# A change to a kernel

A Trainium2 kernel in Tile for eight cores. Each change is traced through the code before it is run; then its result is given, and at the end why.

## The inputs

From the reference program:

~~~python
kernel_name = 'mk_decoder_postln_d1_seqx_r4_3c0ffb'
~~~

The reference program's inputs, by name, type and shape, before any split over the cores:

~~~text
x: bfloat16 [16, 512, 256]
ctx_512: bfloat16 [16, 64, 128]
L0_attn_pre_norm_w: bfloat16 [256]
L0_attn_in_proj_w: bfloat16 [768, 256]
L0_attn_short_w: bfloat16 [768, 1, 3]
L0_attn_short_b: bfloat16 [768]
L0_attn_log_poles: bfloat16 [256, 16, 1]
L0_attn_residues: bfloat16 [256, 16]
L0_attn_D_skip: bfloat16 [256]
L0_attn_out_proj_w: bfloat16 [256, 256]
L0_attn_post_norm_w: bfloat16 [256]
L0_attn_l1_w: bfloat16 [672, 256]
L0_attn_l2_w: bfloat16 [672, 256]
L0_attn_l3_w: bfloat16 [256, 672]
L0_xattn_Wk: bfloat16 [256, 256]
L0_xattn_bk: bfloat16 [256]
L0_xattn_Wq: bfloat16 [256, 256]
L0_xattn_bq: bfloat16 [256]
L0_xattn_Wv: bfloat16 [256, 256]
L0_xattn_bv: bfloat16 [256]
L0_xattn_Wck: bfloat16 [128, 256]
L0_xattn_bck: bfloat16 [256]
L0_xattn_Wcq: bfloat16 [256, 256]
L0_xattn_bcq: bfloat16 [256]
L0_xattn_Wcv: bfloat16 [128, 256]
L0_xattn_bcv: bfloat16 [256]
L0_xattn_Wp: bfloat16 [256, 256]
L0_xattn_bp: bfloat16 [256]
L0_ffn_U1: bfloat16 [256, 64]
L0_ffn_V1: bfloat16 [64, 1024]
L0_ffn_b1: bfloat16 [1024]
L0_ffn_U2: bfloat16 [1024, 64]
L0_ffn_V2: bfloat16 [64, 256]
L0_ffn_b2: bfloat16 [256]
~~~

## The kernel

This version passes the check below. Parts that the changes do not touch are left out, as marked.

~~~python
from contextlib import ExitStack
import concourse.bass as bass
import concourse.tile as tile
from concourse import mybir
from concourse.libnrt import (
    PhysicalAddress,
    get_dma_mask_from_physical,
    logical_to_physical_core_id,
)
BF = mybir.dt.bfloat16
F32 = mybir.dt.float32
I32 = mybir.dt.int32
ACTF = mybir.ActivationFunctionType
ALU = mybir.AluOpType
AX = mybir.AxisListType
POOL = mybir.EngineType.Pool
BY = ((), (1, 3))
R_LO, R_HI = 1e-25, 1e25
def input_shard_spec():
    ax = ("core_a", "core_b", "hbm")
    return {"x": (ax, None, None), "ctx_512": (ax, None, None)}
class Kern:
    def __init__(self, tc, ins, outs):
        self.tc, self.nc, self.ins, self.outs = tc, tc.nc, ins, outs
        self.ev = 0
        self.forced = None
    def order(self, cur, prev):
        if prev is not None:
            self.tc.add_manual_dep(
                cur.ins,
                prev.ins.name,
                mybir.DependencyInfo(mybir.DependencyClass.NoSync, mybir.DependencyReason.DATA),
                reason="psum bank group order",
            )
    def mm(self, chain, out, lhsT, rhs, start, stop, **kw):
        i = self.nc.tensor.matmul(out, lhsT=lhsT, rhs=rhs, start=start, stop=stop, **kw)
        return self.link(chain, i)
    def link(self, chain, i):
        self.order(i, chain[0])
        if self.forced is not None:
            if self.forced[0] is not chain[0]:
                self.order(i, self.forced[0])
            self.forced[0] = i
        chain[0] = i
        return i
    def tr(self, chain, out, in_, ident):
        i = self.nc.tensor.transpose(out, in_, ident)
        return self.link(chain, i)
    def evict(self, out, in_, scale=None):
        nc = self.nc
        self.ev += 1
# ... lines 52 to 61 left out
def kernel(tc, ins, outs):
    nc = tc.nc
    K = Kern(tc, ins, outs)
    order, mm, tr, evict = K.order, K.mm, K.tr, K.evict
    out = outs[0]
    V, A, P = nc.vector, nc.scalar, nc.gpsimd
    L = "L0_attn_"
    X = "L0_xattn_"
    Fp = "L0_ffn_"
    with ExitStack() as es:
        cst = es.enter_context(tc.tile_pool(name="cst", bufs=1))
        wk = es.enter_context(tc.tile_pool(name="wk", bufs=2))
        dram = es.enter_context(tc.tile_pool(name="dram", bufs=1, space=bass.MemoryType.DRAM))
        ps = es.enter_context(tc.tile_pool(name="ps", bufs=4, space=bass.MemoryType.PSUM))
        def C(shape, dt, name):
            return cst.tile(shape, dt, name=name)
        es1 = ExitStack()
        p1 = es1.enter_context(tc.tile_pool(name="p1", bufs=1))
        def C1(shape, dt, name, tag=None):
            return p1.tile(shape, dt, name=name, tag=tag or name)
        ident = C([128, 128], BF, "ident")
        P.memset(ident[:], 1.0)
        P.affine_select(out=ident[:], in_=ident[:], pattern=[[-1, 128]], compare_op=ALU.is_equal,
                        fill=0.0, base=0, channel_multiplier=1)
# ... lines 86 to 102 left out
        def load_x(b):
            nc.sync.dma_start(out=xs[b][:], in_=ins["x"][b].rearrange("(j p) c -> p j c", p=128))
# ... lines 105 to 150 left out
        hmask = C([128, 8], F32, "hmask")
# ... lines 152 to 155 left out
        last = {}
        def rsqrt(dst, src, mul, eps, n):
            t = wk.tile([128, 4], F32, tag="rsq", name="rsq", bufs=4)
            last["rsq"] = V.tensor_scalar(t[:, :n], src, mul, eps, op0=ALU.mult, op1=ALU.add)
            return P.tensor_tensor(dst, t[:, :n], nhalf[:, :n], op=ALU.pow)
        ptv = ps.tile([128, 26], BF, tag="mm", name="ptv")
        ch = [None]
# ... lines 163 to 168 left out
        def sw(k, m):
            return vA[:, 6 * k + m : 6 * k + m + 1]
        def sb(m):
            return vA[:, 18 + m : 19 + m]
        xnT = C1([128, 2, 2, 514], BF, "xnT")
        V.memset(xnT[:, :, :, 0:2], 0.0)
        for b in range(2):
            rstd = wk.tile([128, 4], F32, tag="rstd", name="rstd", bufs=4)
            ss = wk.tile([128, 4], F32, tag="ss", name="ss", bufs=4)
            junk = wk.tile([128, 256], BF, tag="junk", name="junk")
            for j in range(4):
                if j < 2:
                    A.activation(junk[:], xs[b][:, j, :], ACTF.Square, accum_out=ss[:, j : j + 1])
                else:
                    st = wk.tile([128, 6], F32, tag="st", name="st", bufs=4)
                    mv = wk.tile([128, 2], F32, tag="mv1", name="mv", bufs=4)
                    V.bn_stats(st[:], xs[b][:, j, :])
                    V.bn_aggr(mv[:], st[:])
                    m2 = wk.tile([128, 1], F32, tag="m2", name="m2", bufs=4)
# ... lines 188 to 190 left out
            xn = wk.tile([128, 4, 256], BF, tag="xn", name="xn")
            for j in range(4):
                xlast = V.tensor_scalar(xn[:, j, :], xs[b][:, j, :], rstd[:, j : j + 1], None, op0=ALU.mult)
            pt = ps.tile([128, 2, 512], BF, tag="mm", name="pt")
# ... lines 195 to 203 left out
        for i, m in enumerate(taps):
            for k in range(3):
                V.tensor_scalar(diag[:, i, k, :], ident[:], sw(k, m), None, op0=ALU.mult)
            for k in range(2):
                pt = ps.tile([128, 384], F32, tag="mm", name="ptw")
# ... lines 209 to 211 left out
        for k in range(2):
            pt = ps.tile([128, 512], BF, tag="mm", name="ptw")
# ... lines 214 to 217 left out
        ptb = ps.tile([128, 24], BF, tag="mm", name="ptb")
        tr([None], ptb[:], vrB[:], ident[0:24, 0:24])
        vB = C([128, 24], F32, "vB")
# ... lines 221 to 242 left out
        HP = dram.tile([4, 64, 64], BF, name="HP")
# ... lines 244 to 250 left out
        W = {}
# ... lines 252 to 284 left out
        EC = C1([128, 32, 32], F32, "EC")
# ... lines 286 to 297 left out
        U = C1([128, 2, 32, 2, 16], BF, "U")
        def proj1(m, b):
            pz = ps.tile([128, 512], F32, tag="big" if m >= 2 else "mm", name="pz", bufs=2 if m >= 2 else 4)
            ch = [None]
            for k in range(2):
                mm(ch, pz[:], inT[:, k, 128 * m : 128 * m + 128], xnT[:, k, b, 2:514], k == 0, k == 1)
            return pz
        def proj3(i, b, tag, bufs):
            pz = ps.tile([128, 512], F32, tag=tag, name="pz", bufs=bufs)
            ch = [None]
            for k in range(2):
                for t in range(3):
                    mm(ch, pz[:], inT3[:, k, i, 128 * t : 128 * t + 128], xnT[:, k, b, t : t + 512],
                       k == 0 and t == 0, k == 1 and t == 2)
            return pz
        for b in range(2):
            for h in (1, 0):
                pz = proj3(h, b, "mm", 4)
                v = wk.tile([128, 512], BF, tag="v", name="v")
                alast = A.activation(v[:], pz[:], ACTF.Identity, bias=sb(4 + h))
                m = 2 + h
                a = wk.tile([128, 512], BF, tag="xv", name="a")
# ... lines 320 to 330 left out
        for b in range(2):
            for h in range(2):
# ... lines 333 to 335 left out
                for k in (1, 0):
                    s = 2 - k
                    tk = wk.tile([128, 512], BF, tag="tk", name="tk", bufs=4)
# ... lines 339 to 341 left out
        kcm = C([128, 2, 2, 4, 2, 64], BF, "kcm")
        Vc = C([128, 2, 8, 34], BF, "Vc")
        row0 = C([128, 256], BF, "row0")
        achain = [tlast]
        def actf(*args, **kw):
            i = A.activation(*args, **kw)
            order(i, achain[0])
            achain[0] = i
        kfs = []
        def mask_keys():
            for g in range(2):
                for i in range(8):
                    V.tensor_scalar(kcm[:, :, g, i // 2, i % 2, :], kfs[g][:], hmask[:, i : i + 1], None, op0=ALU.mult)
        def cross_kv():
            pt = ps.tile([128, 128], BF, tag="mm", name="ptw")
# ... lines 357 to 359 left out
            for g in range(2):
                pk = ps.tile([128, 2, 64], F32, tag="mm", name="pk")
                mm([None], pk[:].rearrange("p b t -> p (b t)"), W["Wck"][:, 128 * g : 128 * g + 128],
                   ctxT[:, :, 0, :], True, True)
                kf = wk.tile([128, 2, 64], BF, tag="kf", name="kf")
# ... lines 365 to 369 left out
            for b in range(2):
                pv = ps.tile([128, 8, 2, 16], F32, tag="mm", name="pvc")
# ... lines 372 to 379 left out
            pb = ps.tile([128, 256], F32, tag="mm", name="pb")
# ... lines 381 to 385 left out
        def table(func):
            actf(dummy[:], nhalf[:, 0:1], func)
        SB = C1([128, 32, 2, 16], BF, "SB")
        SBm = [C1([128, 32, 2, 16], BF, f"SBm{h}") for h in range(2)]
        for d0 in range(2):
            pS = ps.tile([128, 16, 32], F32, tag="mm", name="pS")
# ... lines 392 to 406 left out
        for h in range(2):
            pY = ps.tile([128, 32, 2, 16], F32, tag="big", name="pY", bufs=2)
# ... lines 409 to 415 left out
        pt = ps.tile([128, 2, 256], BF, tag="mm", name="ptw")
        ch = [None]
# ... lines 418 to 427 left out
        for b in range(2):
            ycs = []
            for h in range(2):
                yc = wk.tile([128, 512], F32, tag="yc", name="yc")
# ... lines 432 to 446 left out
        for i in range(2):
            t = C([128, 2, 672], BF, f"lT{i}")
            for k in range(2):
                pt = ps.tile([128, 672], BF, tag="mm", name="ptw")
# ... lines 451 to 456 left out
        at = es.enter_context(tc.tile_pool(name="at", bufs=2, reuse_waits="tile"))
        fin = C([128, 2, 4, 256], BF, "fin")
        every = C([128, 7, 2, 4, 256], BF, "every")
        Vaug = C([128, 2, 4, 16, 17], BF, "Vaug")
        P.memset(Vaug[:, :, :, :, 16:17], 1.0)
        def layer_norm(pr, dst, act=False, after=None):
            mv = wk.tile([128, 2, 2], F32, tag="mv", name="mv", bufs=4)
            for i in range(2):
                st = wk.tile([128, 6], F32, tag="st", name="st", bufs=4)
                order(V.bn_stats(st[:], pr[i][:]), after)
                V.bn_aggr(mv[:, i, :], st[:])
            rstd = wk.tile([128, 2], F32, tag="lrstd", name="lrstd", bufs=4)
            rl = rsqrt(rstd[:], mv[:, :, 1], 1.0, 1e-5, 2)
            if act:
                nm = wk.tile([128, 1], F32, tag="nm", name="nm", bufs=4)
                V.tensor_scalar(nm[:], mv[:, 1, 0:1], rstd[:, 1:2], -1.0, op0=ALU.mult, op1=ALU.mult)
                A.activation(dst[:, 1, :], pr[1][:], ACTF.Identity, scale=rstd[:, 1:2], bias=nm[:])
            for i in range(1 if act else 2):
                V.tensor_scalar(dst[:, i, :], pr[i][:], mv[:, i, 0:1], rstd[:, i : i + 1],
                                op0=ALU.subtract, op1=ALU.mult)
            return rl
        def half_transposed(t, src, hf):
            pt = ps.tile([128, 2, 256], BF, tag="mm", name="pt")
            ch = [None]
            for k in range(2):
                for i in range(2):
                    tr(ch, pt[:, k, 128 * i : 128 * i + 128], src[:, 2 * hf + i, 128 * k : 128 * k + 128], ident[:])
            d = t[:, :, 256 * hf : 256 * hf + 256]
            if hf:
                V.tensor_copy(d, pt[:])
            else:
                A.copy(d, pt[:])
        x1s = []
        Rs = [C([128, 2, 4, 4, 4], F32, f"R{b}") for b in range(2)]
        base = C([128, 1], F32, "base")
        P.memset(base[:], 2.718281828459045)
        onec = C([128, 1], BF, "onec")
        P.memset(onec[:], 1.0)
        att = {}
        flags = {}
        def check_range(b):
            r = Rs[b][:].rearrange("p a b c d -> p (a b c d)")
            c1 = wk.tile([128, 128], F32, tag="c1", name="c1", bufs=1)
            V.tensor_scalar(c1[:], r, R_HI, None, op0=ALU.is_le)
            c2 = wk.tile([128, 128], F32, tag="c2", name="c2", bufs=1)
            V.scalar_tensor_tensor(c2[:], r, R_LO, c1[:], op0=ALU.is_ge, op1=ALU.mult)
            cnt = wk.tile([128, 1], F32, tag="cnt", name="cnt")
            V.tensor_reduce(cnt[:], c2[:], axis=AX.X, op=ALU.add)
            cb = wk.tile([128, 1], BF, tag="cb", name="cb")
            V.tensor_copy(cb[:], cnt[:])
            pc = ps.tile([1, 1], F32, tag="mm", name="pc")
            mm([None], pc[:], cb[:], onec[:], True, True)
            fl = C([1, 1], I32, f"flag{b}")
            V.tensor_scalar(fl[:], pc[:], -1.0, 16384.0, op0=ALU.mult, op1=ALU.add)
            flags[b] = fl
        def safe_attention(b, tag):
            qT, cqT, ys, yc, yaT = att[b]
            xT = x1s[b][0]
            if tag == "ht":
                t = [at.tile([128, 8, 256], BF, tag="ht", name="fb") for _ in range(2)]
                bufs = [t[i][:, 4 * j : 4 * j + 4, :].rearrange("p a b -> p (a b)") for i in range(2) for j in range(2)]
            else:
                bufs = [at.tile([128, 1024], BF, tag="PT", name="fb", bufs=8)[:] for _ in range(4)]
# ... lines 520 to 522 left out
            m = wk.tile([128, 8], F32, tag="fm", name="fm", bufs=1)
            R = wk.tile([128, 8], F32, tag="fR", name="fR", bufs=1)
            for g in range(2):
                pq = ps.tile([128, 512], F32, tag="mm", name="fk")
# ... lines 527 to 530 left out
            def attend(q, k, v, n, dst, masked):
                pS = ps.tile([128, 512], F32, tag="mm", name="fS")
# ... lines 533 to 542 left out
                pt = ps.tile([128, 512], BF, tag="mm", name="fpt")
# ... lines 544 to 547 left out
                po = ps.tile([128, n, 17], F32, tag="mm", name="fpo")
# ... lines 549 to 576 left out
        def sum_transposed(b, both):
            qT, cqT, ys, yc, yaT = att[b]
            for hf in range(2):
                pt = ps.tile([128, 2, 256], BF, tag="mm", name="pya")
                ch = [None]
                for g in range(2):
                    for q in range(2):
                        qt = 2 * hf + q
                        tr(ch, pt[:, g, 128 * q : 128 * q + 128],
                           ys[:, qt, 8 * g : 8 * g + 8, :].rearrange("p h d -> p (h d)"), ident[:])
                split_evict(yaT[hf], pt, both)
        def guard(b, body):
            rv = nc.values_load(flags[b][0:1, 0:1], engines=mybir.ALL_ENGINES, min_val=0, max_val=16384)
            with tc.If(rv > 0, preferred_fallthrough_block=False):
                body()
        def split_evict(dst, src, b):
            V.tensor_copy(dst[:, 0, :], src[:, 0, :])
            if b:
                A.copy(dst[:, 1, :], src[:, 1, :])
            else:
                V.tensor_copy(dst[:, 1, :], src[:, 1, :])
        def mlp_stage(b):
            y = at.tile([128, 4, 256], BF, tag="y", name="y")
            sxy = at.tile([128, 4, 256], BF, tag="sxy", name="sxy")
            zm = wk.tile([128, 4, 256], BF, tag="xn", name="zm")
            zT = at.tile([128, 2, 512], BF, tag="aT", name="zT", bufs=2)
            for jp in range(2):
                sl = slice(2 * jp, 2 * jp + 2)
                po = ps.tile([128, 2, 256], F32, tag="big" if b else "mm", name="pob", bufs=2 if b else 4)
# ... lines 606 to 611 left out
                junk = wk.tile([128, 256], BF, tag="junk", name="junk")
                ss = wk.tile([128, 4], F32, tag="ss", name="ss", bufs=4)
                for i in range(2):
                    A.activation(junk[:], po[:, i, :], ACTF.Square, accum_out=ss[:, i : i + 1])
                rstd = wk.tile([128, 4], F32, tag="rstd", name="rstd", bufs=4)
# ... lines 617 to 626 left out
            gm = at.tile([112, 6, 512], BF, tag="gm", name="gm", bufs=2)
            for f in range(6):
                p12 = []
                for i in range(2):
                    pl = ps.tile([112, 512], F32, tag="mm", name="pl")
# ... lines 632 to 635 left out
                ge = at.tile([112, 512], BF, tag="ge", name="ge")
                actf(ge[:], p12[0][:], ACTF.Gelu_apprx_tanh)
                V.tensor_tensor(gm[:, f, :], p12[1][:], ge[:], op=ALU.mult)
                if f in BY[b]:
                    yield
            if b == 1:
                table(ACTF.Exp)
            yield
            x1 = C([128, 4, 256], BF, f"x1_{b}")
            x1r = C([128, 4, 256], BF, f"x1r_{b}")
            x1T = at.tile([128, 2, 512], BF, tag="aT", name="x1T", bufs=2)
            x1s.append((x1T, x1r, x1))
            for jp in range(2):
                if jp == 1 and b:
                    yield
                pr = []
                if b == 0:
                    prw = ps.tile([128, 2, 512], F32, tag="big", name="prb", bufs=2)
                for i in range(2):
                    j = 2 * jp + i
                    if b == 0:
                        pr.append(prw[:, i, 0:256])
                    else:
                        pr.append(ps.tile([128, 256], F32, tag="mm", name="prm"))
                    ch = [None]
                    for f in range(6):
                        mm(ch, pr[i][:], gm[:, f, 128 * j : 128 * j + 128], l3T[:, f, :], f == 0, False)
                    mm(ch, pr[i][:], ident[:], sxy[:, j, :], False, True)
                layer_norm(pr, x1[:, 2 * jp : 2 * jp + 2, :], act=True)
                if b == 0:
                    continue
                half_transposed(x1T, x1, jp)
            if b == 0:
                for jp in range(2):
                    yield
                    half_transposed(x1T, x1, jp)
            yield
        def attn_stage(b):
            xT = x1s[b][0]
            qT = at.tile([128, 2, 512], BF, tag="qT", name="qT")
            cqT = at.tile([128, 2, 512], BF, tag="cqT", name="cqT")
            km = [at.tile([128, 8, 512], BF, tag="km", name="km", bufs=3) for _ in range(2)]
            for g in range(2):
                if g:
                    yield
                def proj(nm):
                    pq = ps.tile([128, 512], F32, tag="mm", name="pq")
                    ch = [None]
                    for k in range(2):
                        mm(ch, pq[:], W[nm][:, k, 128 * g : 128 * g + 128], xT[:, k, :], k == 0, k == 1)
                    return pq
                pq = proj("Wk")
                kk = at.tile([128, 512], BF, tag="kk", name="kk")
                V.tensor_scalar(kk[:], pq[:], vB[:, 6 + g : 7 + g], None, op0=ALU.add)
                pq = proj("Wq")
                if b == 0 and g == 0:
                    actf(qT[:, g, :], pq[:], ACTF.Identity, bias=vB[:, 4 + g : 5 + g])
                else:
                    V.tensor_scalar(qT[:, g, :], pq[:], vB[:, 4 + g : 5 + g], None, op0=ALU.add)
                for i in range(8):
                    klast = V.tensor_scalar(km[g][:, i, :], kk[:], hmask[:, i : i + 1], None, op0=ALU.mult)
                pq = proj("Wcq")
                order(V.tensor_scalar(cqT[:, g, :], pq[:], vB[:, 8 + g : 9 + g], None, op0=ALU.add), klast)
            for jp in range(2):
                pv = ps.tile([128, 2, 256], F32, tag="mm", name="pvv")
                ch = [None]
                for i in range(2):
                    j = 2 * jp + i
                    for k in range(2):
                        mm(ch, pv[:, i, :], xT[:, k, 128 * j : 128 * j + 128], W["Wv"][:, k, :], k == 0, k == 1)
                V.tensor_copy(Vaug[:, b, 2 * jp : 2 * jp + 2, :, 0:16],
                              pv[:].rearrange("p i (h d) -> p i h d", d=16))
            x1r, x1 = x1s[b][1:]
            for jp in range(2):
                V.tensor_tensor(x1r[:, 2 * jp : 2 * jp + 2, :], x1[:, 2 * jp : 2 * jp + 2, :],
                                row0[:].unsqueeze(1).broadcast_to([128, 2, 256]), op=ALU.add)
            ys = at.tile([128, 4, 16, 16], BF, tag="ys", name="ys")
            yc = at.tile([128, 4, 16, 16], BF, tag="ycr", name="ycr")
            yield
            def normalise(po, dst, hq):
                R = Rs[b][:, int(dst is yc), hq]
                V.reciprocal(R, po[:, :, :, 16])
                V.tensor_tensor(dst[:, :, 4 * hq : 4 * hq + 4, :], po[:, :, :, 0:16],
                                R.unsqueeze(3).broadcast_to([128, 4, 4, 16]), op=ALU.mult)
                if dst is yc:
                    hs = slice(4 * hq, 4 * hq + 4)
                    V.tensor_tensor(ys[:, :, hs, :], ys[:, :, hs, :], yc[:, :, hs, :], op=ALU.add)
            pts = {}
            pos = {}
            def exp_unit(hq, pieces, key):
                S = ps.tile([128, 1024], F32, tag="big", name="S", bufs=2)
                ch = [None]
                for (h, kt, off, n) in pieces:
                    mm(ch, S[:, off : off + n], km[hq // 2][:, h % 8, 128 * kt : 128 * kt + 128],
                       qT[:, hq // 2, 128 * kt : 512], True, True)
                PT = at.tile([128, 1024], BF, tag="PT", name="PT", bufs=8)
                actf(PT[:], S[:], ACTF.Exp, scale=0.25)
                for (h, kt, off, n) in pieces:
                    pts[h, kt] = (PT, off)
                if key == "B":
                    for o in (0, 512):
                        v = PT[:, o : o + 512].rearrange("p (a t) -> p a t", t=128)[:, 0:4:3, :]
                        P.affine_select(out=v, in_=v, pattern=[[0, 2], [1, 128]],
                                        compare_op=ALU.is_ge, fill=0.0, base=0, channel_multiplier=-1)
                else:
                    n = 2 if key == "A" else 4
                    v = PT[:].rearrange("p (a t) -> p a t", a=n)[:, :, 0:128]
                    last["sel"] = P.affine_select(out=v, in_=v, pattern=[[0, n], [1, 128]],
                                    compare_op=ALU.is_ge, fill=0.0, base=0, channel_multiplier=-1)
            def unit_a(hq, p):
                h0, h1 = 4 * hq + 2 * p, 4 * hq + 2 * p + 1
                exp_unit(hq, [(h0, 0, 0, 512), (h1, 0, 512, 512)], "A")
            def unit_b(hq, p):
                h0, h1 = 4 * hq + 2 * p, 4 * hq + 2 * p + 1
                exp_unit(hq, [(h0, 1, 0, 384), (h0, 3, 384, 128), (h1, 1, 512, 384), (h1, 3, 896, 128)], "B")
            def unit_c(hq):
                exp_unit(hq, [(4 * hq + i, 2, 256 * i, 256) for i in range(4)], "C")
            def unit_x(hq):
                S = ps.tile([128, 1024], F32, tag="big", name="S", bufs=2)
                ch = [None]
                for p in range(2):
                    j = (2 * hq + p) % 4
                    mm(ch, S[:, 512 * p : 512 * p + 512], kcm[:, b, hq // 2, j].rearrange("p e t -> p (e t)"),
                       cqT[:, hq // 2, :], True, True)
                PT = at.tile([128, 1024], BF, tag="PT", name="PT", bufs=8)
                actf(PT[:], S[:], ACTF.Exp, scale=0.25)
                pts["x", hq] = PT
            def pv_pair(hq, p):
                if p == 0:
                    pos[hq] = (ps.tile([128, 4, 4, 17], F32, tag="mm", name="po"), [None])
                po, ch = pos[hq]
                for i in (2 * p, 2 * p + 1):
                    h = 4 * hq + i
                    for qt in range(4):
                        for kt in range(qt + 1):
                            PT, off = pts[h, kt]
                            o = off + 128 * (qt - kt)
                            mm(ch, po[:, qt, i, :], PT[:, o : o + 128], Vaug[:, b, kt, h, :], kt == 0, kt == qt)
                if p == 1:
                    normalise(po, ys, hq)
            def pv_x(hq):
                PT = pts["x", hq]
                po = ps.tile([128, 4, 4, 17], F32, tag="mm", name="po")
                ch = [None]
                for p in range(2):
                    for qt in range(4):
                        mm(ch, po[:, qt, 2 * p : 2 * p + 2, :], PT[:, 512 * p + 128 * qt : 512 * p + 128 * qt + 128],
                           Vc[:, b, 2 * hq + p, :], True, True)
                normalise(po, yc, hq)
            for hq in range(4):
                unit_c(hq)
                if hq:
                    pv_pair(hq - 1, 1)
                unit_a(hq, 0)
                if hq:
                    pv_x(hq - 1)
                unit_b(hq, 0)
                yield
                unit_a(hq, 1)
                unit_b(hq, 1)
                pv_pair(hq, 0)
                unit_x(hq)
                yield
            pv_pair(3, 1)
            pv_x(3)
            yield
            yaT = [at.tile([128, 2, 256], BF, tag="yaT", name="yaT", bufs=2) for _ in range(2)]
            att[b] = (qT, cqT, ys, yc, yaT)
            sum_transposed(b, b)
            check_range(b)
            yield yaT
# ... lines 807 to 809 left out
        def tail_half(b, yaT, hf, keep=None, act=None):
            keep = {} if keep is None else keep
            def held(shape, name):
                if name not in keep:
                    keep[name] = at.tile(shape, BF, tag=name, name=name)
                return keep[name]
            act = b == 1 if act is None else act
            x1r = x1s[b][1]
            ts = slice(2 * hf, 2 * hf + 2)
            x2 = held([128, 2, 256], "x2")
            x2r = held([128, 2, 256], "x2r")
            pr = [ps.tile([128, 256], F32, tag="mm", name="pr") for _ in range(2)]
            for i in range(2):
                ch = [None]
                j = 2 * hf + i
                mm(ch, pr[i][:], ident[:], x1r[:, j, :], True, False)
                for k in range(2):
                    mm(ch, pr[i][:], yaT[hf][:, k, 128 * i : 128 * i + 128], W["Wp"][:, k, :], False, k == 1)
            layer_norm(pr, x2, act=act, after=last["rsq"] if hf else None)
            yield
            xT = at.tile([128, 2, 256], BF, tag="x2T", name="x2T")
            pt = ps.tile([128, 2, 256], BF, tag="mm", name="pt")
            ch = [None]
            for k in range(2):
                for i in range(2):
                    tr(ch, pt[:, k, 128 * i : 128 * i + 128], x2[:, i, 128 * k : 128 * k + 128], ident[:])
            split_evict(xT, pt, b)
            pp = ps.tile([64, 256], F32, tag="mm", name="pp")
            ch = [None]
            for k in range(2):
                mm(ch, pp[:], U1[:, k, :], xT[:, k, :], k == 0, k == 1)
            tk = slice(256 * hf, 256 * hf + 256)
            V.tensor_copy(pT[b][0:64, tk], pp[:])
            V.tensor_tensor(x2r[:], x2[:], b2B[:].unsqueeze(1).broadcast_to([128, 2, 256]), op=ALU.add)
            yield
            ht = held([128, 8, 256], "ht")
            for u in range(2):
                ph = ps.tile([128, 4, 256], F32, tag="big", name="ph", bufs=2)
                ch = [None]
                for i in range(4):
                    f = 4 * u + i
                    mm(ch, ph[:, i, :], V1[:, 128 * f : 128 * f + 128], pT[b][:, tk], True, True)
                actf(ht[:, 4 * u : 4 * u + 4, :], ph[:], ACTF.Gelu_apprx_tanh)
            yield
            pq = ps.tile([64, 256], F32, tag="mm", name="pqq")
            ch = [None]
            for f in range(8):
                mm(ch, pq[:], U2[:, f, :], ht[:, f, :], f == 0, f == 7)
            qq = at.tile([64, 256], BF, tag="qq", name="qq")
            V.tensor_copy(qq[:], pq[:])
            pr = [ps.tile([128, 256], F32, tag="mm", name="pr") for _ in range(2)]
            for i in range(2):
                ch = [None]
                mm(ch, pr[i][:], ident[:], x2r[:, i, :], True, False)
                mm(ch, pr[i][:], qq[:, 128 * i : 128 * i + 128], V2[:], False, True)
            layer_norm(pr, fin[:, b, ts, :], act=b == 1)
            yield
        def exchange(slot, b, t0, t1, cc):
            recv = cc.sems[slot]
            for arm in tc.SwitchCoreId([POOL], n=128):
                rank = arm.logical % 8
                if rank == 0:
                    if slot == 0:
                        cc.wait_entry_barrier(synchronizes=[])
                    cc.wait_inc(recv, 3 * 16 + 4 * 8, acquire=[every[:, :, b, t0:t1]])
                    continue
                dst = logical_to_physical_core_id(arm.logical - rank, arm.node_id_4, trn_type="TRN2")
                pa = PhysicalAddress.from_phys(dst)
                mask = get_dma_mask_from_physical(int(arm) % 128, dst)
                cc.remote_dma(every[:, rank - 1, b, t0:t1].rearrange("p j c -> p (j c)"),
                              fin[:, b, t0:t1].rearrange("p j c -> p (j c)"),
                              remote_sem=recv, pid=pa.pnc, routing_id=pa.rid, dma_engine_mask=mask)
            ov = out.rearrange("(r b) (j p) c -> b r p j c", r=8, b=2, p=128)
            nc.sync.dma_start(out=ov[b, 0][:, t0:t1], in_=fin[:, b, t0:t1])
            for r in range(1, 8):
                nc.sync.dma_start(out=ov[b, r][:, t0:t1], in_=every[:, r - 1, b, t0:t1])
        zr = iter(range(7))
        def clear():
            r = next(zr)
            order(P.memset(every[:, r].rearrange("p b j c -> p (b j c)").bitcast(F32), 0.0), last["sel"])
        def run(g, n):
            r = None
            for _ in range(n):
                r = next(g)
            return r
        l3T = C([112, 6, 256], BF, "l3T")
        def l3_weights():
            for f0 in range(2):
                pt = ps.tile([112, 3, 256], BF, tag="mm", name="ptw")
                ch = [None]
                for f in range(3):
                    for m in range(2):
                        tr(ch, pt[:, f, 128 * m : 128 * m + 128],
                           w3[:, m, 112 * (3 * f0 + f) : 112 * (3 * f0 + f) + 112], ident[:])
                actf(l3T[:, 3 * f0 : 3 * f0 + 3, :], pt[:], ACTF.Copy)
        m0, m1 = mlp_stage(0), mlp_stage(1)
# ... lines 906 to 908 left out
        cross_kv()
        run(m1, 1)
        K.forced = [None]
        run(m0, 1)
        run(m1, 1)
        run(m0, 1)
        run(m1, 1)
        run(m0, 1)
        run(m1, 1)
        K.forced = None
        a0, a1 = attn_stage(0), attn_stage(1)
        run(a0, 1)
        mask_keys()
        run(a0, 2)
        run(m1, 1)
        run(a0, 1)
        run(m1, 1)
        run(a0, 1)
        clear()
        run(a0, 1)
        clear()
        run(a1, 1)
        run(a0, 1)
        clear()
        run(a1, 1)
        run(a0, 1)
        clear()
        run(a0, 2)
        clear()
        run(a0, 1)
        run(a1, 1)
        ya0 = run(a0, 1)
        clear()
        run(a1, 1)
        keep0 = [{}, {}]
        t0 = [tail_half(0, ya0, hf, keep0[hf]) for hf in range(2)]
        run(t0[0], 1)
        run(t0[1], 1)
        run(a1, 2)
        clear()
        run(t0[0], 1)
        run(t0[1], 1)
        run(a1, 1)
        def again0():
            safe_attention(0, "ht")
            for hf in range(2):
                run(tail_half(0, ya0, hf, keep0[hf]), 2)
        guard(0, again0)
        table(ACTF.Gelu_apprx_tanh)
        run(t0[0], 1)
        run(t0[1], 1)
        table(ACTF.Exp)
        run(a1, 1)
        run(t0[0], 1)
        run(a1, 1)
        run(t0[1], 1)
        run(a1, 1)
        table(ACTF.Gelu_apprx_tanh)
        run(a1, 1)
        with tc.collective(replica_groups=[list(range(8))], shared_outs=[every[:]], sems=3) as cc:
            exchange(0, 0, 0, 4, cc)
            ya1 = run(a1, 1)
            guard(1, lambda: safe_attention(1, "PT"))
            t1 = [tail_half(1, ya1, hf) for hf in range(2)]
            run(t1[0], 1)
            run(t1[1], 1)
# ... lines 975 to 983 left out
~~~

## The check

Each version is built for the chip and then run in the instruction-level simulator with its race detector on. The run must end, and the outputs must be finite and agree with the reference within bounds. A version can fail by a data race, a semaphore race, a deadlock, NaN or inf, wrong values, a read of memory that it has not written, or a refusal by the build. The simulator fills memory that was never written with NaN and refuses most reads of bytes that still belong to an earlier tile. Tile gives a tile its slot at its first write; tiles of one tag take their slots in the order in which the code first writes them, while other ready work may be reordered; a deadlock over slots is found when the kernel is built.

## Change 1, to the kernel above

~~~diff
--- before.py
+++ after.py
@@ -16,6 +16,7 @@
 POOL = mybir.EngineType.Pool
 BY = ((), (1, 3))
 R_LO, R_HI = 1e-25, 1e25
+RATE = (0.55, 0.5)
 def input_shard_spec():
     ax = ("core_a", "core_b", "hbm")
     return {"x": (ax, None, None), "ctx_512": (ax, None, None)}
@@ -475,14 +476,14 @@
                 V.tensor_scalar(dst[:, i, :], pr[i][:], mv[:, i, 0:1], rstd[:, i : i + 1],
                                 op0=ALU.subtract, op1=ALU.mult)
             return rl
-        def half_transposed(t, src, hf):
+        def half_transposed(t, src, hf, pool=False):
             pt = ps.tile([128, 2, 256], BF, tag="mm", name="pt")
             ch = [None]
             for k in range(2):
                 for i in range(2):
                     tr(ch, pt[:, k, 128 * i : 128 * i + 128], src[:, 2 * hf + i, 128 * k : 128 * k + 128], ident[:])
             d = t[:, :, 256 * hf : 256 * hf + 256]
-            if hf:
+            if hf or pool:
                 V.tensor_copy(d, pt[:])
             else:
                 A.copy(d, pt[:])
@@ -646,8 +647,6 @@
             x1T = at.tile([128, 2, 512], BF, tag="aT", name="x1T", bufs=2)
             x1s.append((x1T, x1r, x1))
             for jp in range(2):
-                if jp == 1 and b:
-                    yield
                 pr = []
                 if b == 0:
                     prw = ps.tile([128, 2, 512], F32, tag="big", name="prb", bufs=2)
@@ -660,43 +659,55 @@
                     ch = [None]
                     for f in range(6):
                         mm(ch, pr[i][:], gm[:, f, 128 * j : 128 * j + 128], l3T[:, f, :], f == 0, False)
+                        if b and f == 2:
+                            yield (0.40, 0)
                     mm(ch, pr[i][:], ident[:], sxy[:, j, :], False, True)
-                layer_norm(pr, x1[:, 2 * jp : 2 * jp + 2, :], act=True)
+                    if b and i == 0:
+                        yield (0.53, 0)
+                layer_norm(pr, x1[:, 2 * jp : 2 * jp + 2, :], act=b == 0)
+                if b:
+                    yield (0.53, 3 * jp)
+            for jp in range(2):
                 if b == 0:
-                    continue
-                half_transposed(x1T, x1, jp)
-            if b == 0:
-                for jp in range(2):
                     yield
-                    half_transposed(x1T, x1, jp)
+                half_transposed(x1T, x1, jp, pool=b)
+                if b:
+                    yield (0.3, 2 * jp)
             yield
-        def attn_stage(b):
-            xT = x1s[b][0]
-            qT = at.tile([128, 2, 512], BF, tag="qT", name="qT")
-            cqT = at.tile([128, 2, 512], BF, tag="cqT", name="cqT")
-            km = [at.tile([128, 8, 512], BF, tag="km", name="km", bufs=3) for _ in range(2)]
-            for g in range(2):
-                if g:
-                    yield
-                def proj(nm):
-                    pq = ps.tile([128, 512], F32, tag="mm", name="pq")
-                    ch = [None]
-                    for k in range(2):
-                        mm(ch, pq[:], W[nm][:, k, 128 * g : 128 * g + 128], xT[:, k, :], k == 0, k == 1)
-                    return pq
-                pq = proj("Wk")
+        class Attn:
+            def __init__(self, b):
+                self.b = b
+                self.qT = at.tile([128, 2, 512], BF, tag="qT", name="qT")
+                self.cqT = at.tile([128, 2, 512], BF, tag="cqT", name="cqT")
+                self.km = [at.tile([128, 8, 512], BF, tag="km", name="km", bufs=3) for _ in range(2)]
+                self.ys = at.tile([128, 4, 16, 16], BF, tag="ys", name="ys")
+                self.yc = at.tile([128, 4, 16, 16], BF, tag="ycr", name="ycr")
+                self.pts, self.pos = {}, {}
+                self.done = 0
+            def proj_q(self, nm, g):
+                pq = ps.tile([128, 512], F32, tag="mm", name="pq")
+                ch = [None]
+                for k in range(2):
+                    mm(ch, pq[:], W[nm][:, k, 128 * g : 128 * g + 128], x1s[self.b][0][:, k, :], k == 0, k == 1)
+                return pq
+            def step_k(self, g):
+                pq = self.proj_q("Wk", g)
                 kk = at.tile([128, 512], BF, tag="kk", name="kk")
                 V.tensor_scalar(kk[:], pq[:], vB[:, 6 + g : 7 + g], None, op0=ALU.add)
-                pq = proj("Wq")
-                if b == 0 and g == 0:
-                    actf(qT[:, g, :], pq[:], ACTF.Identity, bias=vB[:, 4 + g : 5 + g])
+                self.kk = kk
+            def step_q(self, g):
+                pq = self.proj_q("Wq", g)
+                if self.b == 0 and g == 0:
+                    actf(self.qT[:, g, :], pq[:], ACTF.Identity, bias=vB[:, 4 + g : 5 + g])
                 else:
-                    V.tensor_scalar(qT[:, g, :], pq[:], vB[:, 4 + g : 5 + g], None, op0=ALU.add)
+                    V.tensor_scalar(self.qT[:, g, :], pq[:], vB[:, 4 + g : 5 + g], None, op0=ALU.add)
                 for i in range(8):
-                    klast = V.tensor_scalar(km[g][:, i, :], kk[:], hmask[:, i : i + 1], None, op0=ALU.mult)
-                pq = proj("Wcq")
-                order(V.tensor_scalar(cqT[:, g, :], pq[:], vB[:, 8 + g : 9 + g], None, op0=ALU.add), klast)
-            for jp in range(2):
+                    V.tensor_scalar(self.km[g][:, i, :], self.kk[:], hmask[:, i : i + 1], None, op0=ALU.mult)
+            def step_c(self, g):
+                pq = self.proj_q("Wcq", g)
+                V.tensor_scalar(self.cqT[:, g, :], pq[:], vB[:, 8 + g : 9 + g], None, op0=ALU.add)
+            def step_v(self, jp):
+                b, xT = self.b, x1s[self.b][0]
                 pv = ps.tile([128, 2, 256], F32, tag="mm", name="pvv")
                 ch = [None]
                 for i in range(2):
@@ -705,33 +716,35 @@
                         mm(ch, pv[:, i, :], xT[:, k, 128 * j : 128 * j + 128], W["Wv"][:, k, :], k == 0, k == 1)
                 V.tensor_copy(Vaug[:, b, 2 * jp : 2 * jp + 2, :, 0:16],
                               pv[:].rearrange("p i (h d) -> p i h d", d=16))
-            x1r, x1 = x1s[b][1:]
-            for jp in range(2):
+                x1r, x1 = x1s[b][1:]
                 V.tensor_tensor(x1r[:, 2 * jp : 2 * jp + 2, :], x1[:, 2 * jp : 2 * jp + 2, :],
                                 row0[:].unsqueeze(1).broadcast_to([128, 2, 256]), op=ALU.add)
-            ys = at.tile([128, 4, 16, 16], BF, tag="ys", name="ys")
-            yc = at.tile([128, 4, 16, 16], BF, tag="ycr", name="ycr")
-            yield
-            def normalise(po, dst, hq):
-                R = Rs[b][:, int(dst is yc), hq]
+            def proj(self):
+                order_ = ((self.step_k, 0), (self.step_q, 0), (self.step_c, 0), (self.step_v, 0), (self.step_v, 1),
+                          (self.step_k, 1), (self.step_q, 1), (self.step_c, 1))
+                for f, a in order_:
+                    f(a)
+                    self.done += 1
+                    yield (0.53, 0)
+            def normalise(self, po, dst, hq):
+                ys, yc = self.ys, self.yc
+                R = Rs[self.b][:, int(dst is yc), hq]
                 V.reciprocal(R, po[:, :, :, 16])
                 V.tensor_tensor(dst[:, :, 4 * hq : 4 * hq + 4, :], po[:, :, :, 0:16],
                                 R.unsqueeze(3).broadcast_to([128, 4, 4, 16]), op=ALU.mult)
                 if dst is yc:
                     hs = slice(4 * hq, 4 * hq + 4)
                     V.tensor_tensor(ys[:, :, hs, :], ys[:, :, hs, :], yc[:, :, hs, :], op=ALU.add)
-            pts = {}
-            pos = {}
-            def exp_unit(hq, pieces, key):
+            def exp_unit(self, hq, pieces, key):
                 S = ps.tile([128, 1024], F32, tag="big", name="S", bufs=2)
                 ch = [None]
                 for (h, kt, off, n) in pieces:
-                    mm(ch, S[:, off : off + n], km[hq // 2][:, h % 8, 128 * kt : 128 * kt + 128],
-                       qT[:, hq // 2, 128 * kt : 512], True, True)
+                    mm(ch, S[:, off : off + n], self.km[hq // 2][:, h % 8, 128 * kt : 128 * kt + 128],
+                       self.qT[:, hq // 2, 128 * kt : 512], True, True)
                 PT = at.tile([128, 1024], BF, tag="PT", name="PT", bufs=8)
                 actf(PT[:], S[:], ACTF.Exp, scale=0.25)
                 for (h, kt, off, n) in pieces:
-                    pts[h, kt] = (PT, off)
+                    self.pts[h, kt] = (PT, off)
                 if key == "B":
                     for o in (0, 512):
                         v = PT[:, o : o + 512].rearrange("p (a t) -> p a t", t=128)[:, 0:4:3, :]
@@ -740,70 +753,101 @@
                 else:
                     n = 2 if key == "A" else 4
                     v = PT[:].rearrange("p (a t) -> p a t", a=n)[:, :, 0:128]
-                    last["sel"] = P.affine_select(out=v, in_=v, pattern=[[0, n], [1, 128]],
+                    P.affine_select(out=v, in_=v, pattern=[[0, n], [1, 128]],
                                     compare_op=ALU.is_ge, fill=0.0, base=0, channel_multiplier=-1)
-            def unit_a(hq, p):
-                h0, h1 = 4 * hq + 2 * p, 4 * hq + 2 * p + 1
-                exp_unit(hq, [(h0, 0, 0, 512), (h1, 0, 512, 512)], "A")
-            def unit_b(hq, p):
-                h0, h1 = 4 * hq + 2 * p, 4 * hq + 2 * p + 1
-                exp_unit(hq, [(h0, 1, 0, 384), (h0, 3, 384, 128), (h1, 1, 512, 384), (h1, 3, 896, 128)], "B")
-            def unit_c(hq):
-                exp_unit(hq, [(4 * hq + i, 2, 256 * i, 256) for i in range(4)], "C")
-            def unit_x(hq):
-                S = ps.tile([128, 1024], F32, tag="big", name="S", bufs=2)
-                ch = [None]
-                for p in range(2):
-                    j = (2 * hq + p) % 4
-                    mm(ch, S[:, 512 * p : 512 * p + 512], kcm[:, b, hq // 2, j].rearrange("p e t -> p (e t)"),
-                       cqT[:, hq // 2, :], True, True)
-                PT = at.tile([128, 1024], BF, tag="PT", name="PT", bufs=8)
-                actf(PT[:], S[:], ACTF.Exp, scale=0.25)
-                pts["x", hq] = PT
-            def pv_pair(hq, p):
-                if p == 0:
-                    pos[hq] = (ps.tile([128, 4, 4, 17], F32, tag="mm", name="po"), [None])
-                po, ch = pos[hq]
-                for i in (2 * p, 2 * p + 1):
-                    h = 4 * hq + i
-                    for qt in range(4):
-                        for kt in range(qt + 1):
-                            PT, off = pts[h, kt]
-                            o = off + 128 * (qt - kt)
-                            mm(ch, po[:, qt, i, :], PT[:, o : o + 128], Vaug[:, b, kt, h, :], kt == 0, kt == qt)
-                if p == 1:
-                    normalise(po, ys, hq)
-            def pv_x(hq):
-                PT = pts["x", hq]
+            def unit(self, u):
+                hq, k = divmod(u, 6)
+                if k == 0:
+                    self.exp_unit(hq, [(4 * hq + i, 2, 256 * i, 256) for i in range(4)], "C")
+                elif k == 5:
+                    S = ps.tile([128, 1024], F32, tag="big", name="S", bufs=2)
+                    ch = [None]
+                    for p in range(2):
+                        j = (2 * hq + p) % 4
+                        mm(ch, S[:, 512 * p : 512 * p + 512], kcm[:, self.b, hq // 2, j].rearrange("p e t -> p (e t)"),
+                           self.cqT[:, hq // 2, :], True, True)
+                    PT = at.tile([128, 1024], BF, tag="PT", name="PT", bufs=8)
+                    actf(PT[:], S[:], ACTF.Exp, scale=0.25)
+                    self.pts["x", hq] = PT
+                else:
+                    h0 = 4 * hq + 2 * ((k - 1) // 2)
+                    h1 = h0 + 1
+                    if k % 2:
+                        self.exp_unit(hq, [(h0, 0, 0, 512), (h1, 0, 512, 512)], "A")
+                    else:
+                        self.exp_unit(hq, [(h0, 1, 0, 384), (h0, 3, 384, 128), (h1, 1, 512, 384), (h1, 3, 896, 128)], "B")
+            def pv_head(self, h):
+                hq, i = divmod(h, 4)
+                if i == 0:
+                    self.pos[hq] = (ps.tile([128, 4, 4, 17], F32, tag="mm", name="po"), [None])
+                po, ch = self.pos[hq]
+                for qt in range(4):
+                    for kt in range(qt + 1):
+                        PT, off = self.pts[h, kt]
+                        o = off + 128 * (qt - kt)
+                        mm(ch, po[:, qt, i, :], PT[:, o : o + 128], Vaug[:, self.b, kt, h, :], kt == 0, kt == qt)
+                if i == 3:
+                    self.normalise(po, self.ys, hq)
+            def pv_x(self, hq):
+                PT = self.pts["x", hq]
                 po = ps.tile([128, 4, 4, 17], F32, tag="mm", name="po")
                 ch = [None]
                 for p in range(2):
                     for qt in range(4):
                         mm(ch, po[:, qt, 2 * p : 2 * p + 2, :], PT[:, 512 * p + 128 * qt : 512 * p + 128 * qt + 128],
-                           Vc[:, b, 2 * hq + p, :], True, True)
-                normalise(po, yc, hq)
-            for hq in range(4):
-                unit_c(hq)
-                if hq:
-                    pv_pair(hq - 1, 1)
-                unit_a(hq, 0)
-                if hq:
-                    pv_x(hq - 1)
-                unit_b(hq, 0)
-                yield
-                unit_a(hq, 1)
-                unit_b(hq, 1)
-                pv_pair(hq, 0)
-                unit_x(hq)
-                yield
-            pv_pair(3, 1)
-            pv_x(3)
-            yield
-            yaT = [at.tile([128, 2, 256], BF, tag="yaT", name="yaT", bufs=2) for _ in range(2)]
-            att[b] = (qT, cqT, ys, yc, yaT)
-            sum_transposed(b, b)
-            check_range(b)
-            yield yaT
+                           Vc[:, self.b, 2 * hq + p, :], True, True)
+                self.normalise(po, self.yc, hq)
+            def finish(self):
+                b = self.b
+                yaT = [at.tile([128, 2, 256], BF, tag="yaT", name="yaT", bufs=2) for _ in range(2)]
+                att[b] = (self.qT, self.cqT, self.ys, self.yc, yaT)
+                sum_transposed(b, b)
+                check_range(b)
+                return yaT
+        class Driver:
+            def __init__(self):
+                self.n, self.budget, self.pv, self.bg = 0, 0.0, [], []
+            def add(self, gen, lag=0):
+                self.bg.append([gen, self.n + lag])
+            def step(self, ent):
+                r = next(ent[0], None)
+                if r is None:
+                    self.bg.remove(ent)
+                    return 0.0
+                ent[1] = self.n + r[1]
+                return r[0]
+            def fill(self, rate):
+                self.budget = min(self.budget + rate, 1.0)
+                while self.budget > 0:
+                    if self.pv and self.pv[0][0] <= self.n:
+                        _, cost, fn = self.pv.pop(0)
+                        fn()
+                        self.budget -= cost
+                        continue
+                    ent = next((e for e in self.bg if e[1] <= self.n), None)
+                    if ent is None:
+                        break
+                    self.budget -= self.step(ent)
+            def need(self, a, k):
+                while a.done < k:
+                    self.budget -= self.step(self.bg[0])
+            def unit(self, a, u, rate):
+                hq, k = divmod(u, 6)
+                self.need(a, (2, 2, 2, 2, 2, 3)[k] if hq < 2 else (7, 7, 7, 7, 7, 8)[k])
+                if hq == 0 and k == 4:
+                    self.need(a, 5)
+                a.unit(u)
+                self.n += 1
+                q = self.pv.append
+                if k in (2, 4):
+                    for i in (k - 2, k - 1):
+                        q((self.n + 2, 0.27, lambda h=4 * hq + i: a.pv_head(h)))
+                elif k == 5:
+                    q((self.n + 2, 0.21, lambda: a.pv_x(hq)))
+                self.fill(rate)
+            def drain(self):
+                while self.pv:
+                    self.pv.pop(0)[2]()
         pT = [C([65, 512], BF, f"pT{b}") for b in range(2)]
         for b in range(2):
             P.memset(pT[b][64:65, :], 1.0)
@@ -826,7 +870,7 @@
                 for k in range(2):
                     mm(ch, pr[i][:], yaT[hf][:, k, 128 * i : 128 * i + 128], W["Wp"][:, k, :], False, k == 1)
             layer_norm(pr, x2, act=act, after=last["rsq"] if hf else None)
-            yield
+            yield (0.8, 4)
             xT = at.tile([128, 2, 256], BF, tag="x2T", name="x2T")
             pt = ps.tile([128, 2, 256], BF, tag="mm", name="pt")
             ch = [None]
@@ -841,7 +885,7 @@
             tk = slice(256 * hf, 256 * hf + 256)
             V.tensor_copy(pT[b][0:64, tk], pp[:])
             V.tensor_tensor(x2r[:], x2[:], b2B[:].unsqueeze(1).broadcast_to([128, 2, 256]), op=ALU.add)
-            yield
+            yield (0.6, 99)
             ht = held([128, 8, 256], "ht")
             for u in range(2):
                 ph = ps.tile([128, 4, 256], F32, tag="big", name="ph", bufs=2)
@@ -886,7 +930,7 @@
         zr = iter(range(7))
         def clear():
             r = next(zr)
-            order(P.memset(every[:, r].rearrange("p b j c -> p (b j c)").bitcast(F32), 0.0), last["sel"])
+            P.memset(every[:, r].rearrange("p b j c -> p (b j c)").bitcast(F32), 0.0)
         def run(g, n):
             r = None
             for _ in range(n):
@@ -916,58 +960,73 @@
         run(m0, 1)
         run(m1, 1)
         K.forced = None
-        a0, a1 = attn_stage(0), attn_stage(1)
-        run(a0, 1)
+        def first(gen, n):
+            for _ in range(n):
+                r = next(gen, None)
+                if r is None:
+                    return
+                yield r
+        for _ in range(7):
+            clear()
+        K.forced = [None]
+        D = Driver()
+        a0 = Attn(0)
+        D.add(a0.proj())
+        D.need(a0, 2)
+        D.unit(a0, 0, 0.0)
         mask_keys()
-        run(a0, 2)
-        run(m1, 1)
-        run(a0, 1)
-        run(m1, 1)
-        run(a0, 1)
-        clear()
-        run(a0, 1)
-        clear()
-        run(a1, 1)
-        run(a0, 1)
-        clear()
-        run(a1, 1)
-        run(a0, 1)
-        clear()
-        run(a0, 2)
-        clear()
-        run(a0, 1)
-        run(a1, 1)
-        ya0 = run(a0, 1)
-        clear()
-        run(a1, 1)
-        keep0 = [{}, {}]
-        t0 = [tail_half(0, ya0, hf, keep0[hf]) for hf in range(2)]
-        run(t0[0], 1)
-        run(t0[1], 1)
-        run(a1, 2)
-        clear()
-        run(t0[0], 1)
-        run(t0[1], 1)
-        run(a1, 1)
+        box = []
+        def next_batch():
+            for r in m1:
+                if r is None:
+                    break
+                yield r
+            box.append(Attn(1))
+            yield from box[0].proj()
+        D.add(next_batch())
+        for u in range(1, 24):
+            D.unit(a0, u, RATE[0])
+        while not box:
+            D.step(D.bg[0])
+        a1 = box[0]
+        yas = {}
+        def end0():
+            yas[0] = a0.finish()
+            keep0 = [{}, {}]
+            yas["keep"] = keep0
+            yas["t"] = [tail_half(0, yas[0], hf, keep0[hf]) for hf in range(2)]
+            for t in yas["t"]:
+                D.add(first(t, 2), 3)
+        D.pv.append((D.n + 4, 0.6, end0))
+        for u in range(15):
+            D.unit(a1, u, RATE[1])
+        while D.bg:
+            D.step(D.bg[0])
+        t0, keep0 = yas["t"], yas["keep"]
         def again0():
             safe_attention(0, "ht")
             for hf in range(2):
-                run(tail_half(0, ya0, hf, keep0[hf]), 2)
+                run(tail_half(0, yas[0], hf, keep0[hf]), 2)
+        K.forced = None
         guard(0, again0)
         table(ACTF.Gelu_apprx_tanh)
         run(t0[0], 1)
         run(t0[1], 1)
         table(ACTF.Exp)
-        run(a1, 1)
+        D.unit(a1, 15, RATE[1])
+        D.unit(a1, 16, RATE[1])
+        D.unit(a1, 17, RATE[1])
         run(t0[0], 1)
-        run(a1, 1)
+        D.unit(a1, 18, RATE[1])
+        D.unit(a1, 19, RATE[1])
         run(t0[1], 1)
-        run(a1, 1)
+        for u in range(20, 24):
+            D.unit(a1, u, RATE[1])
+        D.drain()
         table(ACTF.Gelu_apprx_tanh)
-        run(a1, 1)
         with tc.collective(replica_groups=[list(range(8))], shared_outs=[every[:]], sems=3) as cc:
             exchange(0, 0, 0, 4, cc)
-            ya1 = run(a1, 1)
+            ya1 = a1.finish()
             guard(1, lambda: safe_attention(1, "PT"))
             t1 = [tail_half(1, ya1, hf) for hf in range(2)]
             run(t1[0], 1)
~~~

### Trace

1. The hunks, in the diff's order.
- `RATE` is a Python constant.
- `half_transposed` gains `pool`; with it, the hf=0 copy out of PSUM goes to VectorE.
- `mlp_stage`: for b=1, cost/lag tuples are yielded inside the `pr` groups (tag `mm`), `act` becomes `b == 0`, and the transposes move into one loop.
- `attn_stage` becomes `Attn` with the same tags: qT, cqT, km (bufs=3), kk, ys, ycr, PT (8), yaT, `S` on `big` (2), and `pq`, `pvv`, `po` on `mm` (4). The manual order on `klast` goes.
- `Driver` holds a queue `pv` and generators `bg`.
- `tail_half` yields `(0.8, 4)` and `(0.6, 99)`.
- `clear` loses its order on `last["sel"]`, and all seven clears run early.
- The main sequence is driven by D, with `K.forced = [None]` up to `guard(0, ...)`.

2. Is `m1` at the right yield when `next_batch` takes it? `if r is None: break` would end it early on an untagged yield. In the old code two `run(m1, 1)` calls follow `K.forced = None`, and `a1` then reads x1T of batch 1. The old yields left from the one after `table(ACTF.Exp)` were the `jp == 1` yield and the final one, which is exactly two. So `m1` stands after `table(ACTF.Exp)`, and everything it yields from there is a tuple until the last bare `yield`. `x1s.append` for b=1 therefore precedes `box.append(Attn(1))`. The lines of `mlp_stage` left out are not needed for this count. For b=0 the sequence is still layer norm, layer norm, yield, transpose, yield, transpose, yield.

3. Can the driver use a tile before its writer? Batch 0 by hand: `need(a0, 2)` runs step_k(0) and step_q(0), and the budget is -1.06. Unit 0 makes n=1. `mask_keys` follows, ahead of unit 5, the first reader of `kcm`.
- u=1: budget -0.51. u=2: 0.04, step_c(0), done=3. u=3: 0.06, step_v(0), done=4.
- u=4: `self.need(a, 5)` runs step_v(1), budget -1.00; n=5, fill leaves -0.45.
- u=5: 0.10, head 0 runs. Heads 0 and 1 were queued for n=5, so both halves of Vaug exist by then.
- u=8, 9, 11 run step_k(1), step_q(1), step_c(1), so done=7 holds before u=12 and done=8 before u=17.
Every read of qT, km, cqT and Vaug follows its step in code order. The pieces in `pts` are also present: heads 0 and 1 need C, A0 and B0, and are queued at k=2.

4. Does the closure `lambda: a.pv_x(hq)` bind a stale hq? Each call of `Driver.unit` has its own `hq` and `a`, and nothing rebinds them afterwards. The heads use a default argument. Both are right.

5. PT has 8 slots, and delayed PV work could keep more than 8 live. Since PE is forced into code order, a ninth live PT could close a slot cycle. Batch 0: six live after u=5; u=6 makes seven, then heads 1 and 2 run and five remain. u=7 makes six, then head 3 and x leave two. u=8 to u=12 peak at five. At u=13 the old proj entry is removed and `m1` starts. u=14 and 15 finish its first `jp`; u=16 runs head 8, u=17 heads 9 and 10, u=18 has five live, then head 11 and x leave one. After u=23 the live ones are C, A1, B1 and X of hq=3; heads 14, 15 and x wait.

6. The batch change is the tighter place, because `need` drives the budget negative. At box creation n=24, the budget is about 0.28, done=1 for a1, and four PTs are live.
- u=0: step_q(0), -0.25; n=25, head 14. Five live.
- u=1: six live, then head 15 and x of batch 0, leaving two.
- u=2: step_c(0). u=3 (n=28): end0, budget -0.13; four live.
- u=4: two step_v, -1.19, fill to -0.69; five live. u=5: -0.19; six live.
- u=6: seven live, 0.31, heads 0 and 1 run; five remain.
- u=7: six live, 0.27, head 2. u=8: seven live, then head 3 and x leave three.
- u=9 to u=14: at most five live.
The peak is seven of eight. Floating rounding near zero only moves one head or one background step by one unit, and at u=7 and u=8 the count stays at most seven. After the guard, u=15 to u=23 peak at six, and `D.drain()` empties the rest.

7. `mm` has four one-bank slots. Can groups left open over yields use them up? `pv` is FIFO, so one `po` is open at a time, and pv_x's `po` comes after head 3 of its hq. `m1` holds at most two `pr`. The worst sum is one `po`, two `pr` and one transient, which is four; the traced trips reach three. `m1` runs before a1.proj in one generator, so those do not add. In `t0[0]`'s last step `po` of hq=2 is open, `pq` is read out, then two `pr`: three. `S` and `ph` on `big` are read out by their `actf` in code order.

8. Does an interleaved PSUM group lose its partial sum? The Trainium skill (PSUM page) states that a `first_mm` clears bits over its bank and the quadrants it writes, so two groups open in one bank and quadrant would break if both use `first_mm`. Each `pr` and `po` is in its own bank. Inside `po`, each (qt, i) region finishes its kt loop before the next start, and `self.pos[hq]` carries `ch` between heads, so the order holds also with `K.forced = None`.

9. Could km with three slots block? km of a0 takes two, km[0] of a1 the third, and km[1] of a1 needs km[0] of a0. Its last readers are the hq<2 units, up to u=11 of batch 0, long before step_q(1) of a1. `att[b]` does not carry km. yaT of batch 1 is first written in `a1.finish()`, after `guard(0, again0)` and both `t0` steps that read yaT of batch 0. aT still gives x1T1 the slot of zT1.

10. Does lag 99 strand a tail? `while D.bg:` steps regardless of lag: `t0[0]` does its second step, `first` ends, the entry is removed, then `t0[1]` follows. At u=14 no `po` is open, since x of hq=1 ran at u=13. `end0` comes behind x of hq=3 in the queue, so Rs[0] and ys are complete when `a0.finish()` reads them. At the guard a1 has passed unit 14, which is where the old seven `run(a1, ...)` steps also stood.

11. New operands: `V.tensor_copy(d, pt[:])` reads bf16 PSUM on VectorE, which is allowed, and was already the hf=1 path. The `act=False` layer norm is existing code that reads fp32 PSUM. The removed `klast` and `last["sel"]` orders are NoSync hints, with no data wait in them; Tile still tracks km, cqT and `every`. `clear()` has seven ranks and runs seven times, all before the exchange. The bodies of attend, cross_kv, evict, and safe_attention are partly left out and untouched.

12. Weighing: the riskiest new access is the first write of a PT while older heads are delayed by the negative budget around u=4 to u=8 of batch 1. The fill lines close it with seven live of eight. Producers precede consumers through `need`, banks suffice, and no cycle appears, since the dependencies traced point backward in code order. The forecast is a pass, with leftover doubt for scheduler behaviour under the longer forced PE order.

Verdict before the run: it passes the check (chance of passing: 85 in 100).

### Result

The version passed the check.

## Why change 1 passed

A near version read memory that it had not written, or went out of bounds:

~~~text
concourse.bass_interp.WorkerFailure: Worker process crashed during simulation: 1 (exit code 1), 2 (exit code 1), 3 (exit code 1), 4 (exit code 1), 5 (exit code 1), 6 (exit code 1), 7 (exit code 1), 8 (exit code 1)
Worker 1 raised RuntimeError: Attempt to read data for sbuf tensor Vaug_796 (id: 125) accessed memory that's partially uninitialized
(The other workers' errors are in this exception's `raised`, and on stderr.)
~~~

From that version to this one:

~~~diff
--- before.py
+++ after.py
@@ -835,5 +835,5 @@
                 hq, k = divmod(u, 6)
                 self.need(a, (2, 2, 2, 2, 2, 3)[k] if hq < 2 else (7, 7, 7, 7, 7, 8)[k])
-                if hq == 0 and k == 5:
+                if hq == 0 and k == 4:
                     self.need(a, 5)
                 a.unit(u)
@@ -976,11 +976,18 @@
         D.unit(a0, 0, 0.0)
         mask_keys()
-        D.add(m1)
+        box = []
+        def next_batch():
+            for r in m1:
+                if r is None:
+                    break
+                yield r
+            box.append(Attn(1))
+            yield from box[0].proj()
+        D.add(next_batch())
         for u in range(1, 24):
-            if u == 16:
-                a1 = Attn(1)
-                D.need(a0, 8)
-                D.add(a1.proj())
             D.unit(a0, u, RATE[0])
+        while not box:
+            D.step(D.bg[0])
+        a1 = box[0]
         yas = {}
         def end0():
~~~

The place where it could most easily have broken is the first PV work of batch 0. `pv_head` reads `Vaug[:, self.b, kt, h, :]` for all four kt. Rows kt 2 and 3, columns 0:16, come only from `step_v(1)`, a background step paced by the budget. The rule, from the code: the driver issues background work as the budget allows, so the budget does not guarantee that a step of `proj` comes ahead of its reader; for `step_v(1)` ahead of head 0 of batch 0, only `need` does.

In the passing version `if hq == 0 and k == 4:` with `self.need(a, 5)` makes sure that both V steps are issued before unit 4: `step_v(0)` ran at u=3, and `need` runs `step_v(1)`. Unit 4's `fill` is the first that may take heads 0 and 1, due at n=5.

In the near version that test stood at `k == 5`. By hand the budget after u=3 is -0.47 with done=4. Unit 4 adds 0.55, giving 0.08, and n=5, so head 0 runs; `step_v(1)` follows only at u=5. Head 0 therefore reads columns 0:16 of kt 2, then kt 3, unwritten, while column 16 holds the 1.0 of `P.memset(Vaug[:, :, :, :, 16:17], 1.0)`. That fits the message: `Vaug_796`, "partially uninitialized". The message does not name the instruction; by this count head 0 of batch 0 is the first reader of the unwritten rows. The second hunk of the diff changes nothing before u=16, so the moved `need` is what removes this read.

On a chip. No chip run of this version is shown, and a pass in the simulator leaves that open.

The trace in hindsight. The forecast was right. Step 3 decided it, at `self.need(a, 5)` with u=4; the result agrees with its order.

False in step 5: "u=17 heads 9 and 10" and "u=18 has five live, then head 11 and x leave one". Heads 10 and 11 are due at n=19, x at n=20. So u=17 runs head 9 and an `m1` step, u=18 heads 10 and 11, leaving two; x runs at u=19.

False in step 6: "u=15 to u=23 peak at six"; the peak is five.

False in step 9: km[0]'s readers go "up to u=11"; unit 11 reads `kcm`, so u=10 is the last.

Step 12 named the first write of a PT as the riskiest new access; the near version broke at a read of `Vaug` instead. No conclusion changes. The pass settles the closing doubt about the forced PE order for the simulator. Step 11 left unprinted bodies aside.

To carry over. When a kernel moves from fixed order to a budget-driven queue, compute for each queued consumer the first unit whose fill may run it, and check that a hard requirement, not the budget, has issued every producer by then.
